# A change to a kernel

A Trainium2 kernel in raw Bass. Each change is traced through the code before it is run; then its result is given, and at the end why.

## The inputs

From the reference program:

~~~python
kernel_name = 'mk_adaln_d2_jaxref_r8_d8c63c'
~~~

The reference program's inputs, by name, type and shape:

~~~text
L0_attn_x: float32 [16, 256, 128]
L0_attn_Wattn: float32 [128, 384]
L0_attn_battn: float32 [384]
L0_attn_Wproj: float32 [128, 128]
L0_attn_bproj: float32 [128]
L0_attn_embk: float32 [128, 8]
L0_attn_embv: float32 [128, 8]
L0_ffn_gate_w: float32 [128, 8]
L0_ffn_c_fc: float32 [8, 128, 512]
L0_ffn_fc_bias: float32 [8, 1, 512]
L0_ffn_c_proj: float32 [8, 512, 128]
L0_ffn_proj_bias: float32 [8, 1, 128]
L0_c: float32 [16, 128]
L0_wmod: float32 [128, 768]
L1_attn_wq: float32 [128, 128]
L1_attn_bq: float32 [128]
L1_attn_wk: float32 [128, 128]
L1_attn_bk: float32 [128]
L1_attn_wv: float32 [128, 128]
L1_attn_bv: float32 [128]
L1_attn_wo: float32 [128, 128]
L1_attn_bo: float32 [128]
L1_attn_wi1: float32 [64, 128]
L1_attn_bi1: float32 [64]
L1_attn_wi2: float32 [1, 64]
L1_attn_bi2: float32 [1]
L1_ffn_Wr: float32 [128, 8]
L1_ffn_br: float32 [8]
L1_ffn_Wi: float32 [8, 128, 512]
L1_ffn_bi: float32 [8, 512]
L1_ffn_Wg: float32 [8, 128, 512]
L1_ffn_bg: float32 [8, 512]
L1_ffn_Wo: float32 [8, 512, 128]
L1_ffn_bo: float32 [8, 128]
L1_ffn_gamma: float32 [8, 128]
L1_ffn_beta: float32 [8, 128]
L1_c: float32 [16, 128]
L1_wmod: float32 [128, 768]
~~~

## The kernel

This version passes the check below. Parts that the changes do not touch are left out, as marked.

~~~python
from contextlib import ExitStack
import concourse.bass as bass
from concourse import mybir
ALU = mybir.AluOpType
ACT = mybir.ActivationFunctionType
AX = mybir.AxisListType
F32 = mybir.dt.float32
I32 = mybir.dt.int32
U32 = mybir.dt.uint32
BF16 = mybir.dt.bfloat16
P = 128
B, T, C, H = 16, 256, 128, 16
# ... lines 13 to 26 left out
def view(ap, offset, dims):
    return bass.AP(ap.tensor, ap.offset + offset, [list(ap.ap[0])] + dims)
def wait(eng, sem, value):
    if isinstance(value, int) and value <= 0:
        return
    eng.wait_ge(sem, value)
def phase_semaphore(nc, k, name):
# ... lines 34 to 48 left out
def norm_phase(nc, k, name, layer, beside, r, counted):
    with ExitStack() as ctx:
        def sb(n, s, dt=F32):
            return ctx.enter_context(nc.sbuf_tensor(n + name, s, dt))
        def sem(n):
            return phase_semaphore(nc, k, n + name)
# ... lines 55 to 58 left out
        ps_out = ctx.enter_context(nc.psum_tensor("ps_out" + name, [P, 2, CH], F32))
        ps_rows = ctx.enter_context(nc.psum_tensor("ps_rows" + name, [P, 3, CH], F32))
# ... lines 61 to 149 left out
        def _(act):
# ... lines 151 to 154 left out
            def normalise(c):
                act.wait_ge(shift_ready, c // 2 + 1)
                wait(act, back, c - 2)
                for j in range(4):
                    t = 4 * c + j
                    m = act.activation(normed[:, c % 3, j * P:(j + 1) * P], k.x[:, t, :], ACT.Identity,
                                       scale=rstd[:, t:t + 1], bias=shift[:, t:t + 1])
                m.then_inc(norm_act, 1)
            def modulate(c):
                act.wait_ge(back, c + 1)
                for s in range(CH // T):
                    b = c * (CH // T) + s
                    m = act.activation(k.hT[:, b * T:(b + 1) * T], ps_out[:, c % 2, s * T:(s + 1) * T], ACT.Identity,
                                       scale=k.mod[:, layer, 3, b:b + 1], bias=k.mod[:, layer, 2, b:b + 1])
                m.then_inc(h_ready, 1)
            def copy_rows(c):
                act.wait_ge(rows_turned, 2 * c + 1)
                act.activation(r.rows[:, 4 * c:4 * c + 2, :], ps_rows[:, 2 * c % 3, 0:2 * (C + E)].rearrange("p (j c) -> p j c", j=2),
                               ACT.Copy).then_inc(r.rows_act, 1)
# ... lines 174 to 211 left out
def open_phase(nc, d, k, a):
    with ExitStack() as ctx:
        def sb(n, s, dt=F32):
            return ctx.enter_context(nc.sbuf_tensor(n, s, dt))
        def sem(n):
            return phase_semaphore(nc, k, n)
# ... lines 218 to 233 left out
        ps_g = ctx.enter_context(nc.psum_tensor("ps_g0", [P, 2, CH], F32))
        ps_h = ctx.enter_context(nc.psum_tensor("ps_h0", [P, 2, CH], F32))
        ps_q = ctx.enter_context(nc.psum_tensor("ps_q0", [P, CH], F32))
        ps_k = ctx.enter_context(nc.psum_tensor("ps_k0", [P, CH], F32))
        ps_v = ctx.enter_context(nc.psum_tensor("ps_v0", [P, CH], F32))
        ps_m = ctx.enter_context(nc.psum_tensor("ps_m0", [P, CH], F32))
# ... lines 240 to 428 left out
        def _(act):
            def modulate(n):
# ... lines 431 to 433 left out
                for s in range(CH // T):
                    b = n * (CH // T) + s
                    m = act.activation(k.hT[:, b * T:(b + 1) * T], ps_h[:, n % 2, s * T:(s + 1) * T], ACT.Identity,
                                       scale=k.mod[:, 0, 1, b:b + 1], bias=k.mod[:, 0, 0, b:b + 1])
# ... lines 438 to 442 left out
            def normalise(n):
                act.wait_ge(shift_ready, n + 1)
                wait(act, back, n - 1)
                for j in range(4):
                    t = 4 * n + j
                    m = act.activation(normed[:, n % 2, j * P:(j + 1) * P], x_rows[:, t, :], ACT.Identity,
                                       scale=rstd[:, t:t + 1], bias=shift[:, t:t + 1])
# ... lines 450 to 454 left out
            act.activation(cond_exp[:, :, :], cond[:, :, :], ACT.Exp, scale=-1.0).then_inc(exp_ready, 1)
# ... lines 456 to 465 left out
            act.activation(flip_v[:, :], ps_v[:, P:P + HD], ACT.Copy).then_inc(flip_copied, 1)
# ... lines 467 to 555 left out
def rel_attention_phase(nc, k, a):
    with ExitStack() as ctx:
        def sb(n, s, dt=F32):
            return ctx.enter_context(nc.sbuf_tensor(n, s, dt))
        def sem(n):
            return phase_semaphore(nc, k, n)
# ... lines 562 to 570 left out
        gates, wproj = sb("gates0", [P, 2, 2, C]), sb("wproj_b0", [P, 2, C])
        stats = sb("stats_x0", [P, 2, 6])
        warm = sb("warm1", [P, 1])
        ps_s = ctx.enter_context(nc.psum_tensor("ps_s", [P, GROUPS, CH], F32))
        ps_t = ctx.enter_context(nc.psum_tensor("ps_t", [P, 2, CH], F32))
        ps_r = ctx.enter_context(nc.psum_tensor("ps_r", [P, CH], F32))
        ps_y = ctx.enter_context(nc.psum_tensor("ps_y", [P, 2, T], F32))
# ... lines 578 to 580 left out
        inv_copied, y_ready, projd, added = (sem(n) for n in ("inv_copied", "y_ready", "projd", "added"))
# ... lines 582 to 618 left out
        def _(sp):
            def gate_rows(b):
                wait(sp, wproj_ready, b - 1)
                wait(sp, x_biased, b - 1)
                sp.dma_start(gates[:, b % 2, :, :], bass.AP(k.gate_dram.tensor, 6 * C * b, [[0, P], [1, 2 * C]])).then_inc(gates_in[b % 2], 16)
# ... lines 624 to 634 left out
        def _(pool):
# ... lines 636 to 648 left out
            def gate_weights(b):
                pool.wait_ge(gates_in[b % 2], 16 * (b // 2 + 1))
                wait(pool, projd, b - 1)
                pool.tensor_tensor(wproj[:, b % 2, :], a.wproj[:, :], gates[:, b % 2, 0, :], ALU.mult).then_inc(wproj_ready, 1)
                xs = k.x[:, 2 * b:2 * b + 2, :]
                pool.tensor_tensor(xs, xs, view(gates[:, b % 2, 1, :], 0, [[0, 2], [1, C]]), ALU.add).then_inc(x_biased, 1)
# ... lines 655 to 681 left out
        def _(pe):
# ... lines 683 to 709 left out
            def turn(m, part):
# ... lines 711 to 713 left out
                for u in range(part * half, min(n, half + part * half)):
# ... lines 715 to 734 left out
            def values(b, half):
                pe.wait_ge(copied, copies(NP * b + 2 * half + 2))
                pe.wait_ge(v_ready, b + 1)
                if half == 0:
                    wait(pe, added, b)
# ... lines 740 to 809 left out
        def _(dve):
# ... lines 811 to 831 left out
            def add(b):
                dve.wait_ge(projd, b + 1)
                dve.wait_ge(x_biased, b + 1)
                xs = k.x[:, 2 * b:2 * b + 2, :]
                dve.tensor_tensor(xs, ps_y[:, 0, :].rearrange("p (u c) -> p u c", u=2), xs, ALU.add).then_inc(added, 1)
            def statistics(b):
                dve.wait_ge(added, b + 1)
# ... lines 839 to 849 left out
                    shift(m)
                if m == 0:
                    dve.memset(probT[P // 2:P, 0, :, 0:2, :], 0.0)
                    dve.memset(probT[P // 2:P, 2, :, 0:2, :], 0.0).then_inc(low_clear, 1)
                if j == 0 and b >= 2:
                    normalize(b - 2)
                if exists(m - 1):
                    row_sums(m - 1)
                if j == 0 and 1 <= b <= B:
                    invert(b - 1)
                if j == 0 and b >= 2:
                    add(b - 2)
                if j == 1 and b >= 2:
                    statistics(b - 2)
            statistics(B - 1)
        @block.scalar
        def _(act):
            def exp(m):
                act.wait_ge(subbed, m + 1)
                p_ = split(prob[:, m % 2, 0, :], m)
                act.activation(p_, p_, ACT.Exp).then_inc(expd, 1)
            def copy(m):
                j, t = m % NP, turns(m)
                for unit in units(m):
                    act.wait_ge(turned, t + 1)
                    for row, to, n, ch, s in unit:
                        act.activation(probT[to:to + n, store(m, ch), :, (2 * j + s) % 4, :],
                                       ps_t[row:row + n, t % 2, :].rearrange("p (g c) -> p g c", g=GROUPS),
                                       ACT.Copy).then_inc(copied, 1)
                    t += 1
            def copy_rel(m):
                act.wait_ge(rel_done, m + 1)
                wait(act, rel_masked, m - 2)
                act.activation(rel_raw[:, m % 3, :], ps_r[:, 0:T], ACT.Copy).then_inc(rel_copied, 1)
            act.activation(warm[:, :], k.eps[:, 0:1], ACT.Exp)
            for m in range(STEPS):
                b, j = place(m)
                if m == 1:
                    act.wait_ge(low_clear, 1)
                if exists(m - 1):
                    copy(m - 1)
                if exists(m - 2):
                    copy_rel(m - 2)
                if exists(m):
                    exp(m)
KEPT = max(1, int(T * 0.3))
def sparse_loads(sp, d, a):
    def column(name, n):
        return d[name].rearrange("(p o) -> p o", o=1)[0:n, :]
    for i, name in enumerate(("wq", "wk", "wv", "wo")):
        sp.dma_start(a.w_rows[:, i, :], d["L1_attn_" + name]).then_inc(a.w_in, 16)
    sp.dma_start(a.wi1_rows[:, :], d["L1_attn_wi1"]).then_inc(a.w_in, 16)
    sp.dma_start(a.bq[:, :], column("L1_attn_bq", P), allow_slow_non_contiguous=True).then_inc(a.w_in, 16)
    sp.dma_start(a.bi1[:, :], column("L1_attn_bi1", C // 2), allow_slow_non_contiguous=True).then_inc(a.w_in, 16)
    sp.dma_start(a.wi2[:, :], d["L1_attn_wi2"].rearrange("o p -> p o"), allow_slow_non_contiguous=True).then_inc(a.w_in, 16)
    sp.dma_start(a.bi2[:, :], bass.AP(d["L1_attn_bi2"].tensor, 0, [[0, P], [1, 1]]),
                 allow_slow_non_contiguous=True).then_inc(a.w_in, 16)
    for i, name in enumerate(("bk", "bv")):
        sp.dma_start(a.bkv[:, i * C:(i + 1) * C],
                     bass.AP(d["L1_attn_" + name].tensor, 0, [[0, P], [1, C]])).then_inc(a.w_in, 16)
    sp.wait_ge(a.w_in, 16 * 11)
TINY = 2.0 ** -126
def middle_phase(nc, k, r, a):
    with ExitStack() as ctx:
        def sb(n, s, dt=F32):
            return ctx.enter_context(nc.sbuf_tensor(n, s, dt))
        def sem(n):
            return phase_semaphore(nc, k, n)
        w_T = sb("w_T1", [P, 3 * C])
        wi1_T = sb("wi1_T", [P, C // 2])
# ... lines 920 to 926 stand in the diff
        std, rstd, shift = sb("std1", [P, NT]), sb("rstd1", [P, NT]), sb("shift1", [P, NT])
        normed = sb("normed1", [P, 2, CH])
        hT = sb("hT1", [P, 2, CH])
        hid = sb("hid1", [C // 2, 2, CH])
        imp_row = sb("imp_row", [P, NTOK])
        imp_col = sb("imp_col", [P, NT])
        compared = sb("compared", [P, 4, T])
        ps_out = ctx.enter_context(nc.psum_tensor("ps_out1", [P, CH], F32))
        ps_q = ctx.enter_context(nc.psum_tensor("ps_q1", [P, CH], F32))
# ... lines 936 to 941 stand in the diff
        rstd_ready, shift_ready, norm_done = sem("rstd_ready_m"), sem("shift_ready_m"), sem("norm_done_m")
        back, h_ready, const_ready = sem("back_m"), sem("h_ready_m"), sem("const_ready_m")
        w_turned, w_copied, wi2_ready, pool_step = sem("w_turned1"), sem("w_copied1"), sem("wi2_ready"), sem("pool_step_m")
        q_ready, kv_ready, hid_ready, imp_ready = sem("q_ready1"), sem("kv_ready1"), sem("hid_ready1"), sem("imp_ready1")
        q_copied, kv_copied, hid_copied, imp_copied = sem("q_copied1"), sem("kv_copied1"), sem("hid_copied1"), sem("imp_copied1")
        col_turned, col_ready, ranked, bq_ready = sem("col_turned"), sem("col_ready"), sem("ranked"), sem("bq_ready")
        block = ctx.enter_context(nc.Block())
        STEPS = NCH + 5
        def chunk(n):
            return 0 <= n < NCH
        @block.sync
        def _(sp):
            for n in range(LEAD, NCH):
                choice_rows(sp, k, r, n)
# ... lines 956 to 973 stand in the diff
            step(pool.memset(a.head_mask[:, :], 1.0))
            for p in range(4):
                m = a.head_mask[4 * HD * p:4 * HD * (p + 1), :]
                step(pool.affine_select(out=m, in_=m, compare_op=ALU.is_ge, fill=0.0, base=0,
                                        pattern=[[-HD, 4]], channel_multiplier=1))
                step(pool.affine_select(out=m, in_=m, compare_op=ALU.is_ge, fill=0.0, base=HD - 1,
                                        pattern=[[HD, 4]], channel_multiplier=-1))
# ... lines 981 to 987 stand in the diff
                pe.wait_ge(norm_done, n + 1)
                wait(pe, h_ready, n)
                for j in range(4):
                    m = pe.transpose(ps_out[:, j * P:(j + 1) * P], normed[:, n % 2, j * P:(j + 1) * P], k.ident[:, :])
                m.then_inc(back, 1)
            def hidden(n):
                pe.wait_ge(h_ready, n + 1)
                wait(pe, imp_copied, n)
                pe.matmul(ps_i[0:C // 2, :], wi1_T[:, :], hT[:, n % 2, :], start=True, stop=True).then_inc(hid_ready, 1)
            def queries(n):
                wait(pe, q_copied, n)
                pe.matmul(ps_q[:, :], w_T[:, 0:C], hT[:, n % 2, :], start=True, stop=True).then_inc(q_ready, 1)
            def keys_values(n, g):
                wait(pe, kv_copied, 2 * n + g)
                for j in range(2):
                    m = pe.matmul(ps_kv[:, j * 2 * C:(j + 1) * 2 * C], hT[:, n % 2, (2 * g + j) * P:(2 * g + j + 1) * P],
                                  w_T[:, C:3 * C], start=True, stop=True)
                m.then_inc(kv_ready, 1)
            def importance(n):
                pe.wait_ge(hid_copied, n + 1)
                pe.matmul(ps_i[:, :], wi2_rep[:, :], hid[:, n % 2, :], start=True, stop=True).then_inc(imp_ready, 1)
            def columns(n):
                pe.wait_ge(imp_copied, n + 1)
                wait(pe, col_ready, n)
                for j in range(4):
                    t = 4 * n + j
                    m = pe.transpose(ps_col[:, j:j + 1], imp_row[0:1, t * P:(t + 1) * P], k.ident[0:1, 0:1])
                m.then_inc(col_turned, 1)
            for i in range(4):
                pe.transpose(ps_q[:, i * C:(i + 1) * C], a.w_rows[:, i, :], k.ident[:, :])
            pe.transpose(ps_kv[:, 0:C // 2], a.wi1_rows[:, :], k.ident[0:C // 2, 0:C // 2]).then_inc(w_turned, 1)
            for i in range(STEPS):
                if i == 3:
                    pe.wait_ge(w_copied, 3)
                    pe.wait_ge(wi2_ready, 1)
                if chunk(i - 3):
                    hidden(i - 3)
                    queries(i - 3)
                if chunk(i - 2):
                    to_columns(i - 2)
                if chunk(i - 4):
                    columns(i - 4)
                if chunk(i - 3):
                    keys_values(i - 3, 0)
                    importance(i - 3)
                if chunk(i - 3):
                    keys_values(i - 3, 1)
        @block.scalar
# ... lines 1036 to 1045 stand in the diff
                               bias=k.eps[:, 0:1]).then_inc(std_ready, 1)
            def normalize(n):
                act.wait_ge(shift_ready, n + 1)
                wait(act, back, n - 1)
                for j in range(4):
                    t = 4 * n + j
                    m = act.activation(normed[:, n % 2, j * P:(j + 1) * P], k.x[:, t, :], ACT.Identity,
                                       scale=rstd[:, t:t + 1], bias=shift[:, t:t + 1])
                m.then_inc(norm_done, 1)
            def modulate(n):
                act.wait_ge(back, n + 1)
                wait(act, kv_ready, 2 * (n - 1))
                for s in range(CH // T):
                    b = n * (CH // T) + s
                    m = act.activation(hT[:, n % 2, s * T:(s + 1) * T], ps_out[:, s * T:(s + 1) * T], ACT.Identity,
                                       scale=k.mod[:, 1, 1, b:b + 1], bias=k.mod[:, 1, 0, b:b + 1])
                m.then_inc(h_ready, 1)
            def rectify(n):
                act.wait_ge(hid_ready, n + 1)
                wait(act, imp_ready, n - 1)
                act.activation(hid[:, n % 2, :], ps_i[0:C // 2, :], ACT.Relu, bias=a.bi1[:, 0:1]).then_inc(hid_copied, 1)
            def queries(n):
                act.wait_ge(q_ready, n + 1)
                act.activation(a.qT[:, n * CH:(n + 1) * CH], ps_q[:, :], ACT.Identity, scale=QK_SCALE,
                               bias=a.bq[:, 0:1]).then_inc(q_copied, 1)
            def importance(n):
                act.wait_ge(imp_ready, n + 1)
                act.activation(imp_row[:, n * CH:(n + 1) * CH], ps_i[:, :], ACT.Identity, bias=a.bi2[:, 0:1]).then_inc(imp_copied, 1)
            act.wait_ge(w_turned, 1)
            act.activation(w_T[:, :], ps_q[:, 0:3 * C], ACT.Copy).then_inc(w_copied, 1)
            act.activation(a.wo_T[:, :], ps_q[:, 3 * C:4 * C], ACT.Copy).then_inc(w_copied, 1)
            act.activation(wi1_T[:, :], ps_kv[:, 0:C // 2], ACT.Copy).then_inc(w_copied, 1)
            weigh(0)
            weigh(1)
            act.wait_ge(bq_ready, 1)
            for i in range(STEPS):
                if chunk(i - 3):
                    rectify(i - 3)
                    queries(i - 3)
                if chunk(i - 2):
                    modulate(i - 2)
                if chunk(i + 2):
                    weigh(i + 2)
                if chunk(i - 3):
                    importance(i - 3)
                if chunk(i - 1):
                    deviation(i - 1)
                    normalize(i - 1)
# ... lines 1094 to 1099 stand in the diff
                for j in range(4):
                    m = dve.bn_stats(stats[:, j, :], k.x[:, 4 * n + j, :])
                m.then_inc(stats_ready, 1)
                dve.wait_ge(stats_ready, n + 1)
                dve.nop(nofuse=True)
                for j in range(4):
                    m = dve.bn_aggr(moments[:, 4 * n + j, :], stats[:, j, :])
                m.then_inc(var_ready, 1)
            def weigh(n):
                wait(dve, added, n - 1)
                for j in range(4):
# ... lines 1111 to 1117 stand in the diff
                dve.reciprocal(rstd[:, c], std[:, c]).then_inc(rstd_ready, 1)
                dve.wait_ge(rstd_ready, n + 1)
                dve.scalar_tensor_tensor(out=shift[:, c], in0=moments[:, c, 0], scalar=-1.0, in1=rstd[:, c],
                                         op0=ALU.mult, op1=ALU.mult).then_inc(shift_ready, 1)
            def keys_values(n, g):
                u = 2 * n + g
                dve.wait_ge(kv_ready, u + 1)
                dve.tensor_tensor(a.kv[:, 2 * u:2 * u + 2, :], ps_kv[:, :].rearrange("p (j c) -> p j c", j=2),
                                  view(a.bkv[:, :], 0, [[0, 2], [1, 2 * C]]), ALU.add).then_inc(kv_copied, 1)
            def rank(n):
                dve.wait_ge(col_turned, n + 1)
                if n == 0:
                    dve.wait_ge(const_ready, 1)
                dve.tensor_copy(imp_col[:, 4 * n:4 * n + 4], ps_col[:, 0:4]).then_inc(col_ready, 1)
                dve.wait_ge(col_ready, n + 1)
                wait(dve, ranked, n)
                dve.nop(nofuse=True)
                for j in range(4):
                    t = 4 * n + j
                    m = dve.scalar_tensor_tensor(out=compared[:, j, :], in0=imp_row[:, t // 2 * T:(t // 2 + 1) * T],
                                                 scalar=imp_col[:, t:t + 1], in1=before[:, t % 2, :],
                                                 op0=ALU.subtract, op1=ALU.is_gt, accum_out=a.rank[:, t:t + 1])
                m.then_inc(ranked, 1)
            dve.tensor_scalar(wi2_rep[:, :], k.ones[0:C // 2, :], a.wi2[:, 0:1], None, ALU.mult).then_inc(wi2_ready, 1)
            dve.tensor_scalar(a.bq[:, :], a.bq[:, :], QK_SCALE, None, ALU.mult).then_inc(bq_ready, 1)
            dve.wait_ge(w_copied, 3)
            weigh(0)
            for i in range(STEPS):
                if chunk(i - 4):
                    keys_values(i - 4, 1)
                if chunk(i - 5):
                    rank(i - 5)
                if chunk(i - 3):
                    keys_values(i - 3, 0)
                if chunk(i - 1):
                    statistics(i - 1)
                if chunk(i + 1):
                    weigh(i + 1)
                if chunk(i - 1):
                    invert(i - 1)
FLAT = 4 * KEPT
CHUNKS = -(-FLAT // P)
def flat_rows(c):
    return min(P, FLAT - P * c)
def flat_pieces():
    pieces = []
    for h in range(4):
        r = 0
        while r < KEPT:
            c, at = divmod(KEPT * h + r, P)
            n = min(KEPT - r, P - at)
            pieces.append((h, r, n, c, at))
            r += n
    return pieces
def sparse_attention_phase(nc, k, a):
    with ExitStack() as ctx:
        def sb(n, s, dt=F32):
            return ctx.enter_context(nc.sbuf_tensor(n, s, dt))
        def sem(n):
            return phase_semaphore(nc, k, n)
        select = sb("select", [P, 2, 2, KEPT])
        k_diag = sb("k_diag", [P, 2, 4, KEPT])
        v_rows = sb("v_rows1", [KEPT, 2, C])
        k_rows = sb("k_rows1", [P, 2, KEPT])
        v_flat = sb("v_flat1", [P, 3, CHUNKS, 4, 4 * HD])
        prob = sb("prob1", [P, 2, 4, 4, KEPT])
        neg_max = sb("neg_max1", [P, 2, 4, 4])
        probT = sb("probT1", [P, 2, CHUNKS, 4, T])
        row_sum, row_inv = sb("row_sum1", [P, 2, 2, H]), sb("row_inv1", [P, 2, 2, H])
        inv_wide, inv_y = sb("inv_wide1", [P, 2, 2, H, HD]), sb("inv_y1", [P, T])
        y_T, upd = sb("y_T1", [P, 2, T]), sb("upd1", [P, 2, T])
        gates, wo = sb("gates1", [P, B, 2, C]), sb("wo_b1", [P, 2, C])
        ps_s = ctx.enter_context(nc.psum_tensor("ps_s1", [P, 4, CH], F32))
        ps_t = ctx.enter_context(nc.psum_tensor("ps_t1", [P, 2, CH], F32))
        ps_y = ctx.enter_context(nc.psum_tensor("ps_y1", [P, 2, T], F32))
        ps_g = ctx.enter_context(nc.psum_tensor("ps_g1", [P, CH], F32))
# ... lines 1194 to 1197 left out
        gated, added, biased = sem("gated1"), sem("added1"), sem("biased1")
# ... lines 1199 to 1210 left out
        def _(sp):
            sp.dma_start(gates[:, :, :, :].rearrange("p b i c -> p b (i c)"),
                         bass.AP(k.gate_dram.tensor, 3 * C, [[0, P], [6 * C, B], [1, 2 * C]])).then_inc(gates_in, 16)
            sp.wait_ge(values_clear, 1)
            for b in range(B):
                sp.wait_ge(v_ready, b + 1)
                wait(sp, gated, b - 2)
# ... lines 1218 to 1221 left out
        def _(pe):
# ... lines 1223 to 1250 left out
            def values(b, parts):
                pe.wait_ge(copied, 2 * CHUNKS * (b + 1))
                pe.wait_ge(v_in[b % 2], 16 * len(pieces) * (b // 2 + 1))
                wait(pe, gated, b)
# ... lines 1255 to 1319 left out
        def _(act):
            def split_values(b):
# ... lines 1322 to 1324 left out
                act.activation(k_rows[:, b % 2, :], ps_g[:, k_at:k_at + KEPT], ACT.Copy).then_inc(k_copied, 1)
                if b >= 2:
                    act.wait_ge(v_in[b % 2], 16 * len(pieces) * (b // 2))
                act.activation(v_rows[:, b % 2, :], ps_g[0:KEPT, v_at:v_at + C], ACT.Copy).then_inc(v_ready, 1)
# ... lines 1329 to 1332 left out
            def copy(m):
                b, u = m // 2, m % 2
                for c in range(CHUNKS):
                    t, n = CHUNKS * m + c, flat_rows(c)
                    act.wait_ge(turned, t + 1)
                    act.activation(probT[0:n, b % 2, c, :, u * P:(u + 1) * P],
                                   ps_t[0:n, t % 2, :].rearrange("p (g q) -> p g q", g=4), ACT.Copy).then_inc(copied, 1)
            def copy_inv(b):
                act.wait_ge(y_done, b + 1)
                act.activation(inv_y[:, :], ps_y[:, 1, :], ACT.Copy).then_inc(inv_copied, 1)
            def gate(b):
                act.wait_ge(projd, b + 1)
                wait(act, added, b - 1)
                act.activation(upd[:, b % 2, :], ps_y[:, 0, :], ACT.Copy).then_inc(gated, 1)
            split_values(0)
            act.wait_ge(probs_clear, 1)
            for m in range(ROUNDS + 3):
# ... lines 1350 to 1356 left out
                if u == 0 and b >= 2:
                    gate(b - 2)
# ... lines 1359 to 1361 left out
        def _(pool):
# ... lines 1363 to 1378 left out
            def gate_weights(b):
# ... lines 1380 to 1382 left out
                pool.tensor_tensor(wo[:, b % 2, :], a.wo_T[:, :], gates[:, b, 0, :], ALU.mult).then_inc(wo_ready, 1)
                xs = k.x[:, 2 * b:2 * b + 2, :]
                pool.tensor_tensor(xs, xs, view(gates[:, b, 1, :], 0, [[0, 2], [1, C]]), ALU.add).then_inc(biased, 1)
            def add(b):
                pool.wait_ge(gated, b + 1)
                pool.wait_ge(biased, b + 1)
                xs = k.x[:, 2 * b:2 * b + 2, :]
                pool.tensor_tensor(xs, xs, upd[:, b % 2, :].rearrange("p (u c) -> p u c", u=2), ALU.add).then_inc(added, 1)
# ... lines 1391 to 1419 left out
KT = TOPK * NT
# ... lines 1421 to 1462 left out
def route_phase(nc, k, r, name, biased, capacity, weights):
    with ExitStack() as ctx:
        def sb(n, s, dt=F32):
            return ctx.enter_context(nc.sbuf_tensor(n + name, s, dt))
        def sem(n):
            return phase_semaphore(nc, k, n + name)
# ... lines 1469 to 1490 left out
        part_f = sb("part_f", [P, 2, KT])
# ... lines 1492 to 1497 left out
        ps = ctx.enter_context(nc.psum_tensor("ps_route" + name, [P, 3, CH], F32))
# ... lines 1499 to 1532 left out
        def _(act):
            act.wait_ge(gap_ready, 1)
            act.activation(gap[:, :], gap[:, :], ACT.Exp).then_inc(exp_ready, 1)
            for n in range(KT):
# ... lines 1537 to 1539 left out
                act.activation(column_hit[:, n % (2 * GROUP), :], column_eq[:, n // GROUP % 2, n % GROUP, :], ACT.Copy,
                               scale=choice_id[:, n:n + 1]).then_inc(column_ready, 1)
            act.wait_ge(placed, KT)
            act.activation(owner_T[:, :], ps[0:SC, 2, 0:P], ACT.Copy).then_inc(owner_copied, 1)
        @block.vector
        def _(dve):
# ... lines 1546 to 1574 left out
            step(dve.reciprocal(r.weight[:, 0:NT], best[:, :]))
            step(dve.tensor_tensor(r.weight[:, NT:KT], r.weight[:, 0:NT], gap[:, :], ALU.mult))
# ... lines 1577 to 1606 left out
            step(dve.tensor_copy(part_f[:, :, :], part_i[:, :, :]))
            for g in range(KT // GROUP):
                wait(dve, column_ready, GROUP * (g - 1))
                dve.tensor_tensor(column_eq[:, g % 2, :, :], view(column[:, :], 0, [[0, GROUP], [1, SC]]),
                                  view(part_f[:, 0, :], GROUP * g, [[1, GROUP], [0, SC]]), ALU.is_equal).then_inc(eq_ready, 1)
                wait(dve, placed, GROUP * (g - 1))
                dve.tensor_tensor(lane_hit[:, g % 2, :, :], view(lane[:, :], 0, [[0, GROUP], [1, P]]),
                                  view(part_f[:, 1, :], GROUP * g, [[1, GROUP], [0, P]]), ALU.is_equal).then_inc(lane_ready, 1)
# ... lines 1615 to 1623 left out
            if capacity is not None:
                step(dve.scalar_tensor_tensor(out=r.weight[:, :], in0=keep[:, :], scalar=float(capacity), in1=r.weight[:, :],
# ... lines 1626 to 1639 left out
def choice_rows(sp, k, r, n):
    for c in range(TOPK):
        first = c * NT + 4 * n
        sp.dma_start(r.got[:, c, 4 * n:4 * n + 4, :],
                     k.y_dram.rearrange("(n p) c -> p n c", p=P)[:, first:first + 4, :]).then_inc(r.rows_in[n], 16)
def expert_phase(nc, k, r, name, weights, gated, ahead):
# ... lines 1646 to 1649 left out
    with ExitStack() as ctx:
        def sb(n, s, dt=F32):
            return ctx.enter_context(nc.sbuf_tensor(n + name, s, dt))
        def sem(n):
            return phase_semaphore(nc, k, n + name)
# ... lines 1655 to 1661 left out
        act2 = sb("act2", [P, 2, FK, XS]) if gated else None
        y = sb("y", [P, UNROLL, 2, C])
        ps_x = ctx.enter_context(nc.psum_tensor("ps_x" + name, [P, CH], F32))
        ps_h = ctx.enter_context(nc.psum_tensor("ps_h" + name, [P, nf, 2, 2, XS], F32))
        ps_o = ctx.enter_context(nc.psum_tensor("ps_o" + name, [P, 2, CH], F32))
        if gated:
# ... lines 1668 to 1689 left out
        def _(sp):
            if gated:
# ... lines 1692 to 1704 left out
            sp.dma_start(r.gates[:, :, :], bass.AP(k.gate_dram.tensor, r.gates_at, [[0, P], [6 * C, B], [1, C]])).then_inc(r.gates_in, 16)
# ... lines 1706 to 1710 left out
        def _(pe):
# ... lines 1712 to 1732 left out
            def second_layer(j):
                s = j % UNROLL
                pe.wait_ge(g_ready if gated else act_ready, 2 * j + 2)
                wait(pe, out_read if gated else y_ready, j - 1)
# ... lines 1737 to 1749 left out
        def _(act):
            def copy_weights(n):
# ... lines 1752 to 1755 left out
                act.activation(fc[:, s, :, :].rearrange("p l f -> p (l f)"), r.fc[:, bass.ds(e, 1), :, :].rearrange("p o l f -> p (o l f)"), ACT.Copy)
                act.activation(fc_bias[:, s, :], fc_biases[:, bass.ds(e, 1), :, :].rearrange("p o l f -> p (o l f)"), ACT.Copy)
                act.activation(proj[:, s, :, :].rearrange("p f c -> p (f c)"), r.proj[:, bass.ds(e, 1), :, :].rearrange("p o f c -> p (o f c)"),
                               ACT.Copy).then_inc(w_copied, 1)
            if resident:
                act.wait_ge(r.weights_in, 16 * E * (nf + 1))
                act.wait_ge(tables_in, 16 * (nf * FK + nr))
                if gated:
# ... lines 1764 to 1766 left out
            for n in range(-1, XTILES + 1):
                if exists(n):
# ... lines 1769 to 1771 left out
                    for g in range(2):
                        for l in range(nf):
# ... lines 1774 to 1776 left out
                            for f in (2 * g, 2 * g + 1):
                                m = act.activation(out[:, slot % 2, f, 0:w], ps_h[:, l, g, f % 2, 0:w],
                                                   ACT.Tanh if l else ACT.Gelu, scale=0.5 if l else 1.0,
# ... lines 1780 to 1782 left out
                if exists(n):
                    act.wait_ge(x_turned, n + 1)
                    wait(act, fc_ready, 2 * nf * (n - 1))
                    act.activation(x_T[:, n % 2, 0:P * halves(n)], ps_x[:, 0:P * halves(n)], ACT.Copy).then_inc(x_copied, 1)
# ... lines 1787 to 1789 left out
        def _(dve):
            dve.wait_ge(tables_in, 16 * (nf * FK + nr))
            if gated:
                dve.tensor_scalar(fc_biases[:, :, 1, :], fc_biases[:, :, 1, :], 0.5, None, ALU.mult).then_inc(halved, 1)
            def gate(n, g):
                slot, w = n % 2, P * halves(n)
                dve.wait_ge(act_ready, 4 * n + 2 * g + 2)
                a1 = act1[:, slot, 2 * g:2 * g + 2, 0:w]
                dve.scalar_tensor_tensor(out=a1, in0=act2[:, slot, 2 * g:2 * g + 2, 0:w], scalar=1.0, in1=a1,
                                         op0=ALU.add, op1=ALU.mult).then_inc(g_ready, 1)
# ... lines 1800 to 1831 left out
                    m = dve.bn_aggr(moments[:, s % 2, h, :], stats[:, h, :])
                m.then_inc(var_ready, 1)
            def normalize(j, gamma, beta):
                s = j % UNROLL
                dve.wait_ge(inv_ready, j + 1)
                y_free(j)
                for h in range(halves(j)):
                    m = dve.scalar_tensor_tensor(out=y[:, s, h, :], in0=cen[:, s % 2, h, :], scalar=moments[:, s % 2, h, 0:1],
                                                 in1=gamma, op0=ALU.subtract, op1=ALU.mult)
                m.then_inc(scaled, 1)
                dve.wait_ge(scaled, j + 1)
                for h in range(halves(j)):
                    m = dve.scalar_tensor_tensor(out=y[:, s, h, :], in0=y[:, s, h, :], scalar=inv_std[:, s % 2, h:h + 1],
                                                 in1=beta, op0=ALU.mult, op1=ALU.add)
                m.then_inc(y_ready, 1)
            held = {}
            for j in range(-1, XTILES + 1):
                if gated:
                    if exists(j):
                        held[j] = rows(j)
                    if exists(j + 1):
                        gate(j + 1, 0)
                    if exists(j):
                        residual(j, held[j][0])
                    if exists(j + 1):
                        gate(j + 1, 1)
                    if exists(j - 1):
                        normalize(j - 1, held[j - 1][1], held[j - 1][2])
                elif exists(j):
                    finish(j)
        @block.gpsimd
        def _(pool):
            if gated:
                pool.memset(exponent[:, :], -0.5).then_inc(exponent_ready, 1)
                pool.wait_ge(exponent_ready, 1)
            def gather(j):
                slot = j % ROWS
                for h in range(halves(j)):
                    c = first_half(j) + h
                    pool.indirect_dma_start(out=x_rows[:, slot, h, :], out_offset=None, in_=k.h_dram,
                                            in_offset=bass.IndirectOffsetOnAxis(ap=r.token[:, c:c + 1], axis=0)).then_inc(x_in[slot], 16)
            def scatter(j):
                slot = j % UNROLL
                pool.wait_ge(y_ready, j + 1)
                pool.nop(nofuse=True)
                for h in range(halves(j)):
                    c = first_half(j) + h
                    pool.indirect_dma_start(out=k.y_dram, out_offset=bass.IndirectOffsetOnAxis(ap=r.dest[:, c:c + 1], axis=0),
                                            in_=y[:, slot, h, :], in_offset=None).then_inc(stored[slot], 16)
            for j in range(ROWS):
                gather(j)
            for j in range(XTILES + 1):
                if not gated and exists(j - 1):
                    scatter(j - 1)
                if gated and exists(j):
                    pool.wait_ge(var_ready, j + 1)
                    pool.tensor_tensor(inv_std[:, j % 2, 0:halves(j)], moments[:, j % 2, 0:halves(j), 1], exponent[:, 0:halves(j)], ALU.pow).then_inc(inv_ready, 1)
                if exists(j + ROWS):
                    if gated:
                        pool.wait_ge(out_read, j + 1)
                        pool.nop(nofuse=True)
                    elif j == 0:
                        pool.wait_ge(x_turned, j + 1)
                        pool.nop(nofuse=True)
                    gather(j + ROWS)
                if gated and exists(j - 1):
                    scatter(j - 1)
def final_phase(nc, d, k, r):
    with ExitStack() as ctx:
        def sb(n, s, dt=F32):
            return ctx.enter_context(nc.sbuf_tensor(n, s, dt))
# ... lines 1903 to 1909 stand in the diff
        block = ctx.enter_context(nc.Block())
        def chunk(n):
            return 0 <= n < NCH
        @block.scalar
        def _(act):
            for n in range(NCH):
                act.wait_ge(rows_in[n], 16 * TOPK)
                wait(act, both_ready, 4 * (n - 2))
                for j in range(4):
                    t = 4 * n + j
                    act.activation(part[:, n % 3, j, :], got[:, 0, t, :], ACT.Copy, scale=r.weight[:, t:t + 1]).then_inc(part_ready, 1)
        @block.vector
        def _(dve):
            def weigh(n):
                wait(dve, added, n - 2)
                for j in range(4):
                    t = 4 * n + j
                    dve.wait_ge(part_ready, t + 1)
                    dve.scalar_tensor_tensor(out=both[:, n % 3, j, :], in0=got[:, 1, t, :], scalar=r.weight[:, NT + t:NT + t + 1],
                                             in1=part[:, n % 3, j, :], op0=ALU.mult, op1=ALU.add).then_inc(both_ready, 1)
            def add(n):
                dve.wait_ge(gated, n + 1)
                xs = k.x[:, 4 * n:4 * n + 4, :]
                dve.tensor_tensor(xs, xs, both[:, n % 3, :, :], ALU.add).then_inc(added, 1)
            for i in range(NCH + 1):
                if chunk(i):
                    weigh(i)
                if chunk(i - 1):
                    add(i - 1)
        @block.gpsimd
        def _(pool):
            pool.wait_ge(gates_in, 16)
            for n in range(NCH):
                pool.wait_ge(both_ready, 4 * (n + 1))
                y = view(both[:, n % 3, 0, :], 0, [[2 * C, 2], [C, 2], [1, C]])
                pool.tensor_tensor(y, y, view(gates[:, 2 * n, :], 0, [[C, 2], [0, 2], [1, C]]), ALU.mult).then_inc(gated, 1)
        @block.sync
        def _(sp):
            for n in range(LEAD, NCH):
                choice_rows(sp, k, r, n)
            out = d["out"].rearrange("(n p) c -> p n c", p=P)
            for n in range(NCH):
                sp.wait_ge(added, n + 1)
                sp.dma_start(out[:, 4 * n:4 * n + 4, :], k.x[:, 4 * n:4 * n + 4, :]).then_inc(stored, 16)
            sp.wait_ge(stored, 16 * NCH)
def experts(nc, d, k, name, layer, gate_w, gate_b, capacity, weights, gated, ahead, then):
    with ExitStack() as ctx:
        def sb(n, s, dt=F32):
            return ctx.enter_context(nc.sbuf_tensor(n + name, s, dt))
        r = Place()
        r.weight, r.expert = sb("weight", [P, KT]), sb("expert", [P, XTILES], I32)
        r.token, r.dest = sb("token", [P, SC], I32), sb("dest", [P, SC], I32)
        r.resident = True
        if r.resident:
            r.fc, r.proj = sb("fc_all", [P, E, len(weights.fc), FF]), sb("proj_all", [P, E, FK, C])
        r.fc_biases, r.out_rows = sb("fc_biases", [P, E, len(weights.fc), FK]), sb("out_rows", [P, len(weights.rows), E, C])
        with ExitStack() as early:
            def tb(n, s):
                return early.enter_context(nc.sbuf_tensor(n + name, s, F32))
            k.hT = tb("hT", [P, NTOK])
            r.w, r.bias, r.prio, r.later = tb("gate_w", [P, E]), tb("gate_b", [P, E]), tb("prio", [P, E]), tb("earlier", [P, P])
            r.steps, r.tile_no = tb("steps", [P, E, MAXH]), tb("tile_no", [P, XTILES, E])
            r.lane, r.column = tb("lane", [P, P]), tb("column", [P, SC])
            r.choice_id = tb("choice_id", [P, KT])
            r.slot_id = tb("slot_id", [P, SC])
            r.rows = tb("h_rows", [P, NT, C + E])
            norm_phase(nc, k, "_n" + name, layer, route_tables(nc, k, r, name, gate_w, gate_b, weights), r, layer == 0)
            route_phase(nc, k, r, name, gate_b is not None, capacity, weights)
        r.got = sb("got", [P, TOPK, NT, C])
        r.gates, r.gates_in, r.gates_at = sb("gates", [P, B, C]), phase_semaphore(nc, k, "gates_in_" + name), (3 * layer + 2) * C
        r.rows_in = [phase_semaphore(nc, k, f"rows_in{n}_" + name) for n in range(NCH)]
        expert_phase(nc, k, r, "_x" + name, weights, gated, ahead)
        then(r)
def layer0_experts(nc, d, k, ahead, then):
    w = Place()
    w.fc = [(d["L0_ffn_c_fc"], d["L0_ffn_fc_bias"].rearrange("e o f -> (e o) f"))]
    w.proj = d["L0_ffn_c_proj"]
    w.rows = [d["L0_ffn_proj_bias"]]
    experts(nc, d, k, "_m0", 0, d["L0_ffn_gate_w"], None, CAPACITY, w, False, ahead, then)
def layers_between(nc, d, k):
    with ExitStack() as ctx:
        def sb(n, s, dt=F32):
            return ctx.enter_context(nc.sbuf_tensor(n, s, dt))
        a = Place()
        a.qT, a.kv = sb("qT1", [P, NTOK]), sb("kv1", [P, NT, 2 * C])
        a.wo_T = sb("wo_T", [P, C])
        a.rank, a.places = sb("rank", [P, NT]), sb("places", [P, KEPT])
        a.head_mask = sb("head_mask1", [P, 4])
        with ExitStack() as early:
            def tb(n, s):
                return early.enter_context(nc.sbuf_tensor(n, s, F32))
# ... lines 2001 to 2024 left out
        def sb(n, s, dt=F32):
            return ctx.enter_context(nc.sbuf_tensor(n, s, dt))
# ... lines 2027 to 2040 left out
        def sb(n, s, dt=F32):
            return ctx.enter_context(nc.sbuf_tensor(n, s, dt))
# ... lines 2043 to 2090 left out
~~~

## The check

Each version is built for the chip and then run in the instruction-level simulator with its race detector on. The run must end, and the outputs must be finite and agree with the reference within bounds. A version can fail by a data race, a semaphore race, a deadlock, NaN or inf, wrong values, a read of memory that it has not written, or a refusal by the build. The simulator fills memory that was never written with NaN and refuses most reads of bytes that still belong to an earlier tile.

## Change 1, to the kernel above

~~~diff
--- before.py
+++ after.py
@@ -920,7 +920,6 @@
         wi2_rep = sb("wi2_rep", [C // 2, P])
         before = sb("before", [P, 2, T])
         got, rows_in = r.got, r.rows_in
-        part = sb("part", [P, 3, 4, C])
         both = sb("both", [P, 2, 4, C])
         stats = sb("stats1", [P, 4, 6])
         moments = k.moments
@@ -936,6 +935,7 @@
         ps_kv = ctx.enter_context(nc.psum_tensor("ps_kv1", [P, CH], F32))
         ps_i = ctx.enter_context(nc.psum_tensor("ps_i1", [P, CH], F32))
         ps_col = ctx.enter_context(nc.psum_tensor("ps_col1", [P, CH], F32))
+        part = ctx.enter_context(nc.psum_tensor("ps_part1", [P, 2, 4, C], F32))
         part_ready, both_ready, gated, added = sem("part_ready"), sem("both_ready"), sem("gated_m"), sem("added0")
         gates, gates_in = r.gates, r.gates_in
         stats_ready, var_ready, std_ready = sem("stats_ready_m"), sem("var_ready_m"), sem("std_ready_m")
@@ -956,18 +956,13 @@
         @block.gpsimd
         def _(pool):
             step = Chain(pool, pool_step)
-            def add(n):
+            def gate(n):
                 pool.wait_ge(both_ready, 4 * (n + 1))
                 if n == 0:
                     pool.wait_ge(gates_in, 16)
-                y = both[:, n % 2, :, :]
-                pool.tensor_tensor(view(both[:, n % 2, 0, :], 0, [[2 * C, 2], [C, 2], [1, C]]),
-                                   view(both[:, n % 2, 0, :], 0, [[2 * C, 2], [C, 2], [1, C]]),
-                                   view(gates[:, 2 * n, :], 0, [[C, 2], [0, 2], [1, C]]), ALU.mult).then_inc(gated, 1)
-                pool.wait_ge(gated, n + 1)
-                xs = k.x[:, 4 * n:4 * n + 4, :]
-                pool.tensor_tensor(xs, xs, y, ALU.add).then_inc(added, 1)
-            add(0)
+                y = view(both[:, n % 2, 0, :], 0, [[2 * C, 2], [C, 2], [1, C]])
+                pool.tensor_tensor(y, y, view(gates[:, 2 * n, :], 0, [[C, 2], [0, 2], [1, C]]), ALU.mult).then_inc(gated, 1)
+            gate(0)
             step(pool.memset(before[:, :, :], -TINY))
             step(pool.affine_select(out=before[:, :, :], in_=before[:, :, :], compare_op=ALU.is_gt, fill=0.0, base=0,
                                     pattern=[[P, 2], [-1, T]], channel_multiplier=1))
@@ -981,7 +976,7 @@
             pool.iota(a.places[:, :], [[1, KEPT]], base=0, channel_multiplier=0,
                       allow_small_or_imprecise_dtypes=True).then_inc(const_ready, 1)
             for n in range(1, NCH):
-                add(n)
+                gate(n)
         @block.tensor
         def _(pe):
             def to_columns(n):
@@ -1036,10 +1031,10 @@
         def _(act):
             def weigh(n):
                 act.wait_ge(rows_in[n], 16 * TOPK)
-                wait(act, both_ready, 4 * (n - 2))
+                wait(act, both_ready, 4 * (n - 1))
                 for j in range(4):
                     t = 4 * n + j
-                    act.activation(part[:, n % 3, j, :], got[:, 0, t, :], ACT.Copy, scale=r.weight[:, t:t + 1]).then_inc(part_ready, 1)
+                    act.activation(part[:, n % 2, j, :], got[:, 0, t, :], ACT.Copy, scale=r.weight[:, t:t + 1]).then_inc(part_ready, 1)
             def deviation(n):
                 act.wait_ge(var_ready, n + 1)
                 act.activation(std[:, 4 * n:4 * n + 4], moments[:, 4 * n:4 * n + 4, 1], ACT.Sqrt,
@@ -1094,6 +1089,9 @@
         @block.vector
         def _(dve):
             def statistics(n):
+                dve.wait_ge(gated, n + 1)
+                xs = k.x[:, 4 * n:4 * n + 4, :]
+                dve.tensor_tensor(xs, xs, both[:, n % 2, :, :], ALU.add).then_inc(added, 1)
                 dve.wait_ge(added, n + 1)
                 wait(dve, var_ready, n)
                 dve.nop(nofuse=True)
@@ -1111,7 +1109,7 @@
                     t = 4 * n + j
                     dve.wait_ge(part_ready, t + 1)
                     dve.scalar_tensor_tensor(out=both[:, n % 2, j, :], in0=got[:, 1, t, :], scalar=r.weight[:, NT + t:NT + t + 1],
-                                             in1=part[:, n % 3, j, :], op0=ALU.mult, op1=ALU.add).then_inc(both_ready, 1)
+                                             in1=part[:, n % 2, j, :], op0=ALU.mult, op1=ALU.add).then_inc(both_ready, 1)
             def invert(n):
                 c = slice(4 * n, 4 * n + 4)
                 dve.wait_ge(std_ready, n + 1)
@@ -1903,7 +1901,7 @@
         def sem(n):
             return phase_semaphore(nc, k, n)
         got, rows_in = r.got, r.rows_in
-        part = sb("part_f", [P, 3, 4, C])
+        part = ctx.enter_context(nc.psum_tensor("ps_part_f", [P, 3, 4, C], F32))
         both = sb("both_f", [P, 3, 4, C])
         part_ready, both_ready, gated, added = sem("part_ready_f"), sem("both_ready_f"), sem("gated_f"), sem("added_f")
         gates, gates_in, stored = r.gates, r.gates_in, sem("stored_f")
~~~

### Trace

1. The hunks, in order.
 - 920: the SBUF `part` of `middle_phase` ([P,3,4,C]) is removed.
 - 936: `part` becomes a PSUM tensor [P,2,4,C].
 - 956: Pool's `add` becomes `gate`. The gate multiply stays, while the wait on `gated` and the add into `k.x` go.
 - 981: the call in the loop is renamed.
 - 1036: ACT's `weigh` uses slot n % 2 and waits for `both_ready` at 4(n-1).
 - 1094: DVE's `statistics` takes over the add and the increment of `added`.
 - 1111: DVE's `weigh` reads slot n % 2.
 - 1903: `part` in `final_phase` moves to PSUM as [P,3,4,C].

2. PSUM space in `middle_phase`. CH is 4·P = 512, since `normed[:, n % 2, j * P:(j + 1) * P]` runs j over 4 and `normed` is [P,2,CH]. The printed tensors `ps_out`, `ps_q`, `ps_kv`, `ps_i` and `ps_col` take 2048 bytes each, five banks in all. The new tensor takes 2·4·128·4 = 4096 bytes, two banks. Seven banks of eight are used. In `final_phase` the tensor is 6144 bytes, three banks, and none of the printed lines there allocates other PSUM. Space closes.

3. Operand legality. ACT writes fp32 into PSUM, a 4-byte dtype. DVE's `scalar_tensor_tensor` has `in0=got[...]` in SBUF, its scalar in SBUF and `in1=part[...]` in PSUM, so it has one tensor input from PSUM. Pool touches `both` and `gates`, both SBUF, and never `part`. The new DVE add reads `k.x` and `both`, both SBUF. No operand is refused here.

4. Does the add still follow the gate multiply? `gate(n)` waits for `both_ready` at 4(n+1), multiplies in place and increments `gated`. `statistics(n)` waits for `gated` at n+1 before `dve.tensor_tensor(xs, xs, both[:, n % 2, :, :], ALU.add).then_inc(added, 1)`. It then waits for `added` at n+1 before `bn_stats` reads `k.x`, so the read after write on the same engine is covered by a semaphore. Only DVE now increments `added`, and each value has one source. The removed Pool wait on `gated` served only the removed add.

5. Reuse of `both`, two slots. `weigh(n)` has `wait(dve, added, n - 1)`. For n = 2 it waits for `added` ≥ 1, meaning add(0) has finished with slot 0. In the DVE loop, i = 1 runs `statistics(0)` before `weigh(2)`, so that value is reachable. For n = NCH-1 the call `statistics(NCH-3)` likewise comes one line earlier in the same trip. This closes.

6. Can the tighter ACT wait deadlock? ACT trip i runs `weigh(i+2)`, which waits for `both_ready` ≥ 4(i+1), all four pieces of DVE `weigh(i)`. DVE runs `weigh(i)` in trip i-1 and `weigh(0)` before the loop.
 - Start: ACT calls `weigh(0)` with a wait of -4 (skipped) and `weigh(1)` with 0 (skipped). At i = 0, `weigh(2)` waits for 4, from DVE's `weigh(0)`, which needs only `part_ready` 1..4 and `w_copied` 3. ACT has issued both.
 - Middle, i = 5: ACT `weigh(7)` waits for 24, DVE's `weigh(5)` in trip 4. Before it, DVE trip 4 runs `keys_values(0,1)`, `keys_values(1,0)` and `statistics(3)`. Those need `h_ready` for chunk 1, which ACT's `modulate(1)` gave in trip 3, `hidden(1)` and `queries(1)` on PE, and `gated` 4, which follows DVE's `weigh(3)` of trip 2. PE's `columns(0)`, in the same PE trip, needs `imp_copied` 1, given by ACT trip 3. PE's `to_columns(2)` needs `norm_done` 3, given by ACT trip 3. No prerequisite lies after ACT's stalled line.
 - Last: `weigh(NCH-1)` is issued at i = NCH-3, with DVE's producer in trip NCH-4. The same distances hold.
 No cycle results.

7. Reuse of `part` slots by bytes. ACT's `weigh(2)` overwrites slot 0 after `both_ready` ≥ 4, which DVE increments on completing its four reads of `weigh(0)`. ACT's `weigh(3)` waits for 8. In `final_phase`, three slots go with `wait(act, both_ready, 4 * (n - 2))`: n = 3 waits for 4, the end of chunk 0. Byte reuse is ordered. Each byte is written before its read, by `dve.wait_ge(part_ready, t + 1)`.

8. Is ordering by bytes enough in PSUM? One slot is 4·128·4 = 2048 bytes. All printed PSUM tensors are whole multiples of 2048 bytes, so slot 0 is one bank and slot 1 another. The four pieces j of a chunk therefore share a bank and all four partition quadrants. ACT runs, for j = 0..3:
 `act.activation(part[:, n % 2, j, :], ...).then_inc(part_ready, 1)`
 with no wait between the pieces. DVE runs
 `dve.wait_ge(part_ready, t + 1)`
 and then reads `part[:, n % 2, j, :]`.
 Take n = 2, slot 0, t = 8. Once ACT completes piece 0, `part_ready` is 9 and DVE may start reading bytes 0..511 of that bank. ACT goes straight on to write piece 1 at bytes 512..1023 of the same bank. ACT would next wait for DVE only in `weigh(3)`, and DVE waits only for piece 0. Nothing orders the read of piece 0 against the write of pieces 1, 2 and 3.

9. Does some line hold DVE back until all four pieces are done? For chunk 0, `dve.wait_ge(w_copied, 3)` precedes `weigh(0)`, but ACT issues the `w_copied` instructions before its own `weigh(0)`, so that wait can end before piece 1. For later chunks the wait is on `added` n-1, which does not depend on ACT's current pieces. The overlap is open. The Trainium skill's PSUM page says that two different engines on one bank and quadrant at once collide, ScalarE writes against VectorE reads included, even at disjoint columns. The error is raised, and colliding reads mostly return wrong data. It asks for semaphore guards by bank and quadrant rather than by address. In SBUF the per-piece handshake was harmless; in a bank it is not.

10. Is the overlap possible in time? An ACT instruction over 128 elements takes a few hundred cycles by the skill's figures, and DVE starts as soon as the first increment arrives. With `rows_in` already met for a chunk, ACT's second piece runs while DVE reads the first. `final_phase` repeats it: ACT writes `part[:, n % 3, j, :]` with `.then_inc(part_ready, 1)` per piece, and DVE's `weigh` waits t + 1 per piece. Different chunks lie in different banks and do not collide.

11. Weighing. The moved add, the slot counts, space, operand rules and the tightened wait all close. The open fault is the unguarded sharing of one PSUM bank by ACT writes and DVE reads within a chunk, first met in `middle_phase` `weigh(0)` or the next chunk. The forecast is a PSUM bank conflict. The doubt left is whether the detector judges ACT against DVE at disjoint columns as the chip does.

Verdict before the run: it fails with a data race (chance of passing: 27 in 100).

### Result

The version failed with a data race.

~~~text
PsumBankConflict: PSUM bank conflict (core 0): DVE READ(ps_part1) and the earlier Activation WRITE(ps_part1) both use PSUM bank 5, partitions 0-31, and nothing orders them: the earlier instruction is Activation instruction #807 and engine DVE is only synchronized with Activation instructions through #804.
Prior Instruction I-14871 : ACT Activation out=[dt.float32@ps_part1_set+384:[[1024, 128], [1, 128]]] in=[dt.float32@got_m0_set+384:[[8192, 128], [1, 128]], 0, dt.float32@weight_m0_set+3:[[64, 128], [1, 1]], 0] func=ActivationFunctionType.Copy  update:S[part_ready]++1
Current Instruction I-15066 : DVE TensorScalarPtr wait:S[part_ready]>=1 out=[dt.float32@both_set:[[1024, 128], [1, 128]]] in=[dt.float32@got_m0_set+4096:[[8192, 128], [1, 128]], dt.float32@weight_m0_set+32:[[64, 128], [1, 1]], dt.float32@ps_part1_set:[[1024, 128], [1, 128]]] op0=AluOpType.mult reverse0=False op1=AluOpType.add reverse1=False apply_transpose=False is_tensor_scalar_addr=False is_scalar_tensor_tensor=True is_tensor_tensor_scan=False negate_second_output=False  update:S[both_ready]++1
~~~

## Trying a fix

Step 8 found this: Activation #807 writes `ps_part1`+384, piece 3, while the DVE read of piece 0 waits for `part_ready` 1, reaching only #804. Bank 5 needs a whole-chunk handshake. Waiting in DVE's `weigh` keeps ACT free; `final_phase` has the same slip.

~~~diff
--- before.py
+++ after.py
@@ -1108,5 +1108,5 @@
                 for j in range(4):
                     t = 4 * n + j
-                    dve.wait_ge(part_ready, t + 1)
+                    dve.wait_ge(part_ready, 4 * (n + 1))
                     dve.scalar_tensor_tensor(out=both[:, n % 2, j, :], in0=got[:, 1, t, :], scalar=r.weight[:, NT + t:NT + t + 1],
                                              in1=part[:, n % 2, j, :], op0=ALU.mult, op1=ALU.add).then_inc(both_ready, 1)
@@ -1923,5 +1923,5 @@
                 for j in range(4):
                     t = 4 * n + j
-                    dve.wait_ge(part_ready, t + 1)
+                    dve.wait_ge(part_ready, 4 * (n + 1))
                     dve.scalar_tensor_tensor(out=both[:, n % 3, j, :], in0=got[:, 1, t, :], scalar=r.weight[:, NT + t:NT + t + 1],
                                              in1=part[:, n % 3, j, :], op0=ALU.mult, op1=ALU.add).then_inc(both_ready, 1)
~~~

DVE reads a bank only after all four writes of its chunk. ACT returns to that bank only after `both_ready` has counted all four reads, in both phases. The larger count cannot deadlock, because ACT issues the four pieces with no wait between them. No space changes. The remaining risk is a second fault in the moved add or in PSUM reuse between phases, which the printed waits make unlikely. Chance of passing: 91 in 100.

The patched version passed the check.

The run confirms that both phases pass the simulator's check with the whole-chunk wait; the patched version was not run on a chip. The patch cures the fault and gives up DVE's reading of one piece while ACT writes the next. The `final_phase` hunk was not tested alone. The forecast's "which the printed waits make unlikely" is false for PSUM reuse between phases: those waits order accesses within a phase, and that part was a guess.

## Why change 1 failed

The rule is from the Trainium skill's PSUM page: two engines are kept apart by bank × quadrant, not by address. Before the change `part` lay in SBUF, where disjoint bytes needed no order, so a handshake per piece was enough. A chip would be harmed too wherever the accesses overlap: the page measures ScalarE writes against VectorE reads at disjoint columns as `PSUM_COLLISION`, with colliding reads mostly wrong.

The trace in hindsight. The trace's forecast was right. Step 8 decided it, and step 9 showed that nothing held DVE back in chunk 0.

Step 6's waits hold, but its label is wrong in "Middle, i = 5": the message's weight offset 32 gives NT = 32, so NCH = 8, and `weigh(7)` at i = 5 is the last call, the same trip as its "Last" case.

Step 9 is false in "For later chunks the wait is on `added` n-1": for chunk 1 that value is 0 and `wait` returns at once. Its "The overlap is open" is also false for chunks 3 and later of `middle_phase`: before DVE's `weigh(n)`, `invert(n - 3)` waits for `std_ready`, which ACT's `deviation(n - 3)` gives after the four pieces of `weigh(n)` in the same ACT trip. Only chunks 0 to 2 are open there.

Step 10 is false in "Different chunks lie in different banks": chunks n and n + 2 share a bank in `middle_phase`, as do chunks n and n + 3 in `final_phase`. They do not collide because ACT's wait on `both_ready` orders them.

Step 8's "All printed PSUM tensors are whole multiples of 2048 bytes" rested partly on XS, whose definition is left out. Bank 5 in the message agrees with the alignment of slot 0.

The result settles step 11's doubt: the detector does object at disjoint columns. The failing run did not report `final_phase`; the patched version mends it as well.

To carry over. When a buffer that two engines hand over piece by piece moves from SBUF to PSUM, check which pieces share a bank and quadrant, and whether every two accesses there by different engines are ordered, in either direction, rather than only those on the same bytes.
